# A change to a kernel

A Trainium2 kernel in raw Bass. Each change is traced through the code before it is run; then its result is given, and at the end why.

## The inputs

From the reference program:

~~~python
kernel_name = 'mk_vit_tower_d1_tok_img512_r4_b901d8'
~~~

The reference program's inputs, by name, type and shape:

~~~text
x: float32 [4, 3, 224, 224]
L0_tok_W: float32 [128, 48]
L0_tok_b: float32 [128]
L0_tok_cls: float32 [1, 1, 128]
L0_attn_Wq: float32 [128, 128]
L0_attn_bq: float32 [128]
L0_attn_Wk: float32 [128, 128]
L0_attn_bk: float32 [128]
L0_attn_Wv: float32 [128, 128]
L0_attn_bv: float32 [128]
L0_attn_Wa: float32 [1, 128]
L0_attn_ba: float32 [1]
L0_attn_Wb: float32 [1, 128]
L0_attn_bb: float32 [1]
L0_attn_cwq: float32 [128, 1, 4]
L0_attn_cbq: float32 [128]
L0_attn_cwk: float32 [128, 1, 4]
L0_attn_cbk: float32 [128]
L0_attn_cwv: float32 [128, 1, 4]
L0_attn_cbv: float32 [128]
L0_attn_norm_w: float32 [128]
L0_attn_Wg: float32 [128, 128]
L0_attn_bg: float32 [128]
L0_attn_Wo: float32 [128, 128]
L0_attn_bo: float32 [128]
L0_ffn_gfc1_w: float32 [128, 128]
L0_ffn_gfc1_b: float32 [128]
L0_ffn_gfc2_w: float32 [8, 128]
L0_ffn_gfc2_b: float32 [8]
L0_ffn_W1: float32 [512, 128]
L0_ffn_b1: float32 [512]
L0_ffn_W2: float32 [128, 512]
L0_ffn_b2: float32 [128]
L0_ffn_ln_g: float32 [128]
L0_ffn_ln_b: float32 [128]
L0_ffn_tv_W1: float32 [8, 512, 128]
L0_ffn_tv_b1: float32 [8, 512]
L0_ffn_tv_W2: float32 [8, 128, 512]
L0_ffn_tv_b2: float32 [8, 128]
L0_ffn_tv_ln_g: float32 [8, 128]
L0_ffn_tv_ln_b: float32 [8, 128]
~~~

## The kernel

This version passes the check below. Parts that the changes do not touch are left out, as marked.

~~~python
import concourse.bass as bass
from concourse import mybir
from contextlib import ExitStack
F32 = mybir.dt.float32
ALU = mybir.AluOpType
ACT = mybir.ActivationFunctionType
AX = mybir.AxisListType
NB = 4
IMG, PATCH = 224, 4
GRID = IMG // PATCH
TOK = GRID * GRID + 1
D = 128
C = 128
STEPS = -(-TOK // C)
LAST = TOK - C * (STEPS - 1)
PIX = 3 * PATCH * PATCH
KX = PIX + 3
TAPS = 4
HIST = TAPS - 1
LEVELS = 7
EPS = 1e-5
F = 512
FB = F // D
NE = 8
LN_MERGE = 0.03
GROUP = 4
GROUPS = STEPS // GROUP
UNITS = GROUPS + 1
def need(engine, semaphore, value):
    if not isinstance(value, int) or value > 0:
        engine.wait_ge(semaphore, value)
def apart(engine):
    engine.nop(nofuse=True)
def vit_tower(nc, x, tok_WT, tok_b, tok_cls, projections, biases, taps_kvq, norm_w, WoT, bo, gfc1_wT, gfc1_b, gfc2_wT, gfc2_b, W1, b1, W2, b2, ln_g, ln_b,
              tv_W1, tv_b1, tv_W2, tv_b2, tv_ln_g, tv_ln_b, out):
    ctx = ExitStack()
    with ctx:
        def sb(name, shape, dt=F32):
            return ctx.enter_context(nc.sbuf_tensor(name, shape, dt))
        def sem(name):
            return ctx.enter_context(nc.semaphore(name))
        ident = sb("ident", [D, D])
        ident4 = sb("ident4", [D, NB, D])
        ident0 = sb("ident0", [D, D])
        masks = sb("masks", [D, LEVELS, D // 2])
        mask_x = sb("mask_x", [D, KX])
        mask_1 = sb("mask_1", [D, KX])
        ones = sb("ones", [D, D])
        half_neg = sb("half_neg", [D, 4])
        half_pos = sb("half_pos", [D, 4])
        euler = sb("euler", [D, 8])
        We = sb("We", [D, D])
        SA = sb("SA", [D, 516])
        SB = sb("SB", [D, 512])
# ... lines 55 to 63 left out
        def tile(n, *shape):
            at = offset[0]
            offset[0] += n
            t = work[:, at:at + n]
            if len(shape) == 2:
                return t.rearrange("p (a c) -> p a c", a=shape[0])
            if len(shape) == 3:
                return t.rearrange("p (a b c) -> p a b c", a=shape[0], b=shape[1])
            return t
        xt = [tile(NB * C, NB, C) for _ in range(2)]
        XW = HIST + C
        xs = [tile(NB * XW, NB, XW) for _ in range(2)]
        rmat = tile(NB * KX, NB, KX)
# ... lines 77 to 80 left out
        qT = [tile(NB * D, NB, D) for _ in range(2)]
# ... lines 82 to 92 left out
        Y = [tile(NB * C, NB, C) for _ in range(2)]
        X = [tile(NB * C, NB, C) for _ in range(2)]
# ... lines 95 to 100 left out
        sq_q = tile(NB * D, NB, D)
# ... lines 102 to 108 left out
        attention_end = offset[0]
        stats1 = sb("stats1", [D, NB, 6])
        mv1 = sb("mv1", [D, NB, 2])
        var1e = sb("var1e", [D, NB])
        rstd1 = sb("rstd1", [D, NB])
        logit = sb("logit", [D, 8])
        expo = sb("expo", [D, 8])
        expo1 = sb("expo1", [D, 8])
        ab = sb("ab", [D, 8])
        ssk = sb("ssk", [D, NB])
        kn2 = sb("kn2", [D, NB])
        rk2 = sb("rk2", [D, NB])
        cneg = sb("cneg", [D, NB])
        knorm = sb("knorm", [D, NB])
        vsum = sb("vsum", [D, NB])
        vmean = sb("vmean", [D, NB])
        qn2e = [sb(f"qn2e{i}", [D, NB]) for i in range(2)]
        glast = sb("glast", [1, NB])
        gs = [sb(f"gs{i}", [D, 8]) for i in range(2)]
# ... lines 128 to 134 left out
        bank = [ctx.enter_context(nc.psum_tensor(f"bank{i}", [D, 512], F32)) for i in range(8)]
        blk_ps, X_ps, small_ps = bank[0], bank[2], bank[7]
        def by4(t):
            return t[:, :].rearrange("p (b c) -> p b c", b=NB)
        def by32(t):
            return t[:, 0:NB * 32].rearrange("p (b c) -> p b c", b=NB)
        def by64(t):
            return t[:, 0:NB * 64].rearrange("p (b c) -> p b c", b=NB)
        PRO = 7000
# ... lines 144 to 169 left out
        con = sem("con")
# ... lines 171 to 178 left out
        stats1_done = sem("stats1_done")
# ... lines 180 to 186 left out
        xs_ready = sem("xs_ready")
        xs_shifted = sem("xs_shifted")
        kvg_ps = sem("kvg_ps")
        kvg_ready = sem("kvg_ready")
        logit_ps = sem("logit_ps")
        logit_ready = sem("logit_ready")
        expo_ready = sem("expo_ready")
        expo1_ready = sem("expo1_ready")
        ab_ready = sem("ab_ready")
        q_ps = sem("q_ps")
        qT_ready = sem("qT_ready")
        kT_ps = sem("kT_ps")
        kT_ready = sem("kT_ready")
        alpha_ps = sem("alpha_ps")
        decay_ready = sem("decay_ready")
        glast_ready = sem("glast_ready")
        ssk_ready = sem("ssk_ready")
        kn2_ready = sem("kn2_ready")
        rk2_ready = sem("rk2_ready")
        cneg_ready = sem("cneg_ready")
        knorm_ready = sem("knorm_ready")
        vsum_ready = sem("vsum_ready")
        vmean_ready = sem("vmean_ready")
        vt_ready = sem("vt_ready")
        cdecay_ready = sem("cdecay_ready")
        kd_ready = sem("kd_ready")
        kk_ps = sem("kk_ps")
        kq_ps = sem("kq_ps")
        B_ready = sem("B_ready")
        P_ready = sem("P_ready")
        sqq_ready = sem("sqq_ready")
        qq_ps = sem("qq_ps")
        qn2_ready = sem("qn2_ready")
        g_ps = sem("g_ps")
        gs_ready = sem("gs_ready")
        gate_ready = sem("gate_ready")
        blk_ps_done = sem("blk_ps_done")
        blk_ready = sem("blk_ready")
        Xps_done = sem("Xps_done")
        Y5ps_done = sem("Y5ps_done")
        pairs_ready = sem("pairs_ready")
# ... lines 228 to 262 left out
        def half(t, b, k, second):
            m = 1 << k
            if b is None:
                return t.rearrange("p b (n h m) -> p b n h m", h=2, m=m)[:, :, :, second, :]
            return t[:, b, :].rearrange("p (n h m) -> p n h m", h=2, m=m)[:, :, second, :]
        def on(j, lag):
            return not isinstance(j, int) or 0 <= j + lag < STEPS
        first, last = -2, STEPS + 1
        LOOP = (4, STEPS - 3)
        assert (LOOP[1] - LOOP[0]) % 2 == 0
        def iterations(engine, body):
            for j in range(first, LOOP[0]):
                body(j, j % 2)
            with engine.Fori(LOOP[0], LOOP[1] - 1, 2) as j:
                body(j, 0)
                body(j + 1, 1)
            for j in range(LOOP[1], last + 1):
                body(j, j % 2)
        DVE_PRO = 15
        LE, LF, LI, LC, LH = 2, 1, 0, -1, -2
        X_FIRST = 4
        block = ctx.enter_context(nc.Block())
        def row1(v):
            return v.rearrange("(a n) -> a n", a=1)
        def col1(v):
            return v.rearrange("(p a) -> p a", a=1)
# ... lines 289 to 297 left out
        W_IN = 16 * len(weights_early)
        ffn = make_ffn(nc, ctx, sb, sem, work, locals())
        @block.sync
        def _(sp):
            sp.wait_ge(We_zero, 1)
            for dst, src in embedding:
                sp.dma_start(dst, src).then_inc(we_in, 16)
            for dst, src in weights_early[0::2]:
                sp.dma_start(dst, src).then_inc(w_in, 16)
            ffn["load"](sp)
            ffn["sync"](sp)
        @block.scalar
        def _(act):
# ... lines 311 to 315 left out
            def body(j, par):
# ... lines 317 to 344 left out
                if on(j, LC):
                    s = j + LC
                    act.wait_ge(qm_ps, s + 1)
                    act.wait_ge(gs_ready, s + 1)
                    need(act, o_ready, s)
                    for b in range(NB):
# ... lines 351 to 353 left out
                if on(j, LF):
                    s = j + LF
                    act.wait_ge(kvg_ready, NB * (s + 1))
                    need(act, kn2_ready, s)
                    for b in range(NB):
                        ins = nc.scalar.activation(sq[:, b, :], kvg[p][:, b, 0:D], ACT.Square, accum_out=ssk[:, b:b + 1])
                    ins.then_inc(ssk_ready, 1)
                    act.wait_ge(q_ps, s + 1)
                    need(act, qm_ps, s - 1)
                    nc.scalar.activation(qT[p], by4(bank[4]), ACT.Silu).then_inc(qT_ready, 1)
                    act.wait_ge(kT_ps, s + 1)
                    nc.scalar.copy(kT[p], by4(bank[3])).then_inc(kT_ready, 1)
                if on(j, LC):
                    s = j + LC
                    act.wait_ge(o_ready, s + 1)
                    need(act, ovar_ready, s)
                    for b in range(NB):
                        ins = nc.scalar.activation(sq_o[:, b, :], o[:, b, :], ACT.Square, accum_out=so2[:, b:b + 1])
                    ins.then_inc(so2_ready, 1)
                if on(j, LH):
# ... lines 374 to 402 left out
                if on(j, LE):
# ... lines 404 to 406 left out
                    need(act, q_ps, s - 1)
                    nc.scalar.copy(xs[par][64:64 + KX, :, 1:XW], xs[par][0:KX, :, 0:XW - 1]).then_inc(xs_shifted, 1)
            iterations(act, body)
            ffn["scalar"](act)
        @block.gpsimd
        def _(pool):
            nc.gpsimd.memset(ones[:, :], 1.0).then_inc(ones_set, 1)
            nc.gpsimd.memset(masks[:, :, :], 1.0).then_inc(ones_set, 1)
            nc.gpsimd.memset(half_neg[:, :], -0.5)
            nc.gpsimd.memset(half_pos[:, :], 0.5)
            nc.gpsimd.memset(euler[:, :], 2.718281828459045).then_inc(ones_set, 1)
            pool.wait_ge(ones_set, 3)
            nc.gpsimd.affine_select(out=ident[:, :], in_=ones[:, :], pattern=[[-1, D]], compare_op=ALU.is_equal,
                                    fill=0.0, base=0, channel_multiplier=1).then_inc(con, 1)
            pool.wait_ge(con, 1)
            nc.gpsimd.affine_select(out=ident0[:, :], in_=ident[:, :], pattern=[[1, D]], compare_op=ALU.is_gt,
                                    fill=0.0, base=0, channel_multiplier=0)
            for b in range(NB):
                nc.gpsimd.tensor_copy(ident4[:, b, :], ident[:, :])
            nc.gpsimd.affine_select(out=mask_1[:, :], in_=ones[:, 0:KX], pattern=[[1, KX]], compare_op=ALU.is_equal,
                                    fill=0.0, base=-(PIX + 1), channel_multiplier=0)
            nc.gpsimd.affine_select(out=mask_x[:, :], in_=ones[:, 0:KX], pattern=[[1, KX]], compare_op=ALU.not_equal,
                                    fill=0.0, base=-(PIX + 1), channel_multiplier=0)
            sel = ((selA, 3, 2), (selB, 1, 0))
            for t, low, high in sel:
                nc.gpsimd.affine_select(out=t[:, 0:64], in_=ones[0:TAPS, 0:64], pattern=[[0, 64]],
# ... lines 433 to 437 left out
            nc.gpsimd.affine_select(out=onehot1, in_=ones[0:1, :], pattern=[[1, D]],
                                    compare_op=ALU.is_equal, fill=0.0, base=-(PIX + 1), channel_multiplier=0).then_inc(con, 1)
            pool.wait_ge(con, 2)
            pool.wait_ge(zeroed, 1)
            pool.wait_ge(x_first_in, 16)
            pool.wait_ge(we_in, 16 * len(embedding))
            def level_masks():
                for k in range(LEVELS):
# ... lines 446 to 448 left out
                    nc.gpsimd.affine_select(out=v, in_=v, pattern=[[-2 * m, n], [0, m]], compare_op=ALU.is_ge,
                                            fill=0.0, base=-m, channel_multiplier=1).then_inc(con, 1)
                pool.wait_ge(con, 2 + LEVELS)
                for k in range(LEVELS):
# ... lines 453 to 455 left out
                    nc.gpsimd.affine_select(out=v, in_=v, pattern=[[2 * m, n], [0, m]], compare_op=ALU.is_ge,
                                            fill=0.0, base=2 * m - 1, channel_multiplier=-1).then_inc(con, 1)
            def body(j, par):
                p = 1 - par
                if on(j, LE):
# ... lines 461 to 465 left out
                    apart(pool)
                    nc.gpsimd.tensor_copy(xt[par][0:KX, :, :], xc[:, :, bass.ds(s * C, C)]).then_inc(xt_ready, 1)
                if on(j, LE):
                    s = j + LE
                    if not isinstance(s, int) or s > 0:
# ... lines 471 to 473 left out
                        apart(pool)
                        nc.gpsimd.tensor_copy(xs[par][0:KX, :, 0:HIST], xs[p][0:KX, :, C:XW]).then_inc(hist_ready, 1)
                    else:
                        nc.gpsimd.memset(xs[par][0:KX, :, 0:HIST], 0.0).then_inc(hist_ready, 1)
                if on(j, LH):
                    s = j + LH
                    pool.wait_ge(mv2_ready, s + 1)
                    need(pool, rstd2_ready, s)
                    apart(pool)
                    nc.gpsimd.tensor_scalar(var2e[:, :], mv2[:, :, 1], EPS, None, ALU.add).then_inc(var2e_ready, 1)
                    pool.wait_ge(var2e_ready, s + 1)
                    need(pool, ln2_kept, s)
                    nc.gpsimd.tensor_tensor(rstd2[:, :], var2e[:, :], half_neg[:, :], ALU.pow).then_inc(rstd2_ready, 1)
                if on(j, LF):
                    s = j + LF
                    pool.wait_ge(logit_ready, s + 1)
                    need(pool, expo1_ready, s)
                    nc.gpsimd.tensor_tensor(expo[:, :], euler[:, :], logit[:, :], ALU.pow).then_inc(expo_ready, 1)
                    pool.wait_ge(qT_ready, s + 1)
                    need(pool, qq_ps, s)
                    nc.gpsimd.tensor_tensor(sq_q, qT[p], qT[p], ALU.mult).then_inc(sqq_ready, 1)
                if on(j, LE):
                    s = j + LE
                    pool.wait_ge(mv1_ready, s + 1)
                    need(pool, rstd1_ready, s)
                    apart(pool)
                    nc.gpsimd.tensor_scalar(var1e[:, :], mv1[:, :, 1], EPS, None, ALU.add).then_inc(var1e_ready, 1)
                    pool.wait_ge(var1e_ready, s + 1)
                    need(pool, rmask_done, s)
                    nc.gpsimd.tensor_tensor(rstd1[:, :], var1e[:, :], half_neg[:, :], ALU.pow).then_inc(rstd1_ready, 1)
                    pool.wait_ge(rstd1_ready, s + 1)
                    need(pool, rb_ps, s)
                    nc.gpsimd.tensor_tensor(rmat, mask_x[:, :].unsqueeze(1).broadcast_to([D, NB, KX]),
                                            rstd1[:, :].unsqueeze(2).broadcast_to([D, NB, KX]), ALU.mult).then_inc(rmask_done, 1)
                    pool.wait_ge(rmask_done, s + 1)
                    nc.gpsimd.tensor_tensor(rmat, rmat, mask_1[:, :].unsqueeze(1).broadcast_to([D, NB, KX]),
                                            ALU.add).then_inc(rmat_ready, 1)
                if on(j, LF):
# ... lines 512 to 516 left out
                    nc.gpsimd.tensor_tensor(cdecay, decay, cneg[:, :].unsqueeze(2).broadcast_to([D, NB, C]),
                                            ALU.mult).then_inc(cdecay_ready, 1)
                if on(j, LC):
                    s = j + LC
# ... lines 521 to 553 left out
        def _(dve):
            done = [0]
            def step_done(ins):
                done[0] += 1
                ins.then_inc(pro_dve, 1)
                dve.wait_ge(pro_dve, done[0])
# ... lines 560 to 569 left out
            def fold_weights():
                dve.wait_ge(con, 2)
                dve.wait_ge(zeroed, 1)
                for t in X:
                    nc.vector.tensor_copy(t, ident4[:, :, :])
                dve.wait_ge(we_in, 16 * len(embedding))
                dve.wait_ge(w_in, W_IN)
                step_done(nc.vector.tensor_reduce(wsum[0:KX, :], We[0:KX, :], AX.X, ALU.add))
                step_done(nc.vector.tensor_scalar(wmean[0:KX, :], wsum[0:KX, :], 1.0 / D, None, ALU.mult))
                step_done(nc.vector.tensor_scalar(Wc[0:KX, :], We[0:KX, :], wmean[0:KX, :], None, ALU.subtract))
                step_done(nc.vector.tensor_scalar(Wo_T[:, :], nat[:, 0, :], nw_col, None, ALU.mult))
                step_done(nc.vector.tensor_copy(gfc1_T[:, :], nat[:, 1, :]))
                dve.wait_ge(pro_pe, 1)
                step_done(nc.vector.tensor_copy(WcT.rearrange("p (h c) -> p h c", h=2)[:, :, 0:KX],
                                                bank[3][:, 0:KX].unsqueeze(1).broadcast_to([D, 2, KX])))
                dve.wait_ge(pro_pe, 2)
                step_done(nc.vector.tensor_copy(fold[:, 0:512], bank[5][:, :]))
                step_done(nc.vector.tensor_copy(fold[:, 512:514], bank[6][:, 0:2]))
                for dst, taps in ((SA, bank[0]), (SB, bank[4])):
                    step_done(nc.vector.tensor_tensor(dst[:, 0:256], taps[:, 0:256], fold[:, 0:256], ALU.mult))
                    dst_q = dst[:, 386:514] if dst is SA else dst[:, 384:512]
                    step_done(nc.vector.tensor_tensor(dst_q, taps[:, 256:384], fold[:, 384:512], ALU.mult))
                step_done(nc.vector.tensor_tensor(SA[:, 0:256], bank[2][:, 0:256], SA[:, 0:256], ALU.add))
                step_done(nc.vector.tensor_tensor(SA[:, 386:514], bank[2][:, 256:384], SA[:, 386:514], ALU.add))
                nc.vector.memset(SA[64:128, 256:386], 0.0)
                nc.vector.tensor_copy(SA[0:64, 256:384], fold[0:64, 256:384])
                step_done(nc.vector.tensor_copy(SA[0:64, 384:386], fold[0:64, 512:514]))
                assert done[0] == DVE_PRO
            def body(j, par):
                p = 1 - par
                def new_blocks(k):
                    if not on(j, LI):
                        return
                    s = j + LI
                    dve.wait_ge(blk_ps_done, 6 * s + k)
                    need(dve, Xps_done, 6 * (s - 1) + k)
                    if k == 6:
                        nc.vector.tensor_copy(N6[64:128], by64(blk_ps)[64:128]).then_inc(blk_ready, 1)
                    elif k == 5:
                        for r in (32, 96):
                            ins = nc.vector.tensor_copy(N5[r:r + 32], by32(blk_ps)[r:r + 32])
                        ins.then_inc(blk_ready, 1)
                    else:
                        m = 1 << k
                        nc.vector.tensor_tensor(half(newblk[k], None, k, 0), by64(blk_ps).rearrange("p b (n m) -> p b n m", m=m),
                                                masks[:, k, :].unsqueeze(1).broadcast_to([D, NB, 64]).rearrange("p b (n m) -> p b n m", m=m),
                                                ALU.mult).then_inc(blk_ready, 1)
                def grow(k):
                    if not on(j, LI):
                        return
                    s = j + LI
                    dve.wait_ge(Xps_done, 6 * s + k)
                    x = half(X[par], None, k, 1)
                    nc.vector.tensor_tensor(x, by64(X_ps).rearrange("p b (n m) -> p b n m", m=1 << k), x, ALU.add).then_inc(X_ready, 1)
                    dve.wait_ge(X_ready, 5 * s + k + 1)
                    nc.vector.transpose(Y[par].rearrange("p b c -> p (b c)"), X[par].rearrange("p b c -> p (b c)")).then_inc(Y_ready, 1)
# ... lines 626 to 632 left out
                if on(j, LC):
                    s = j + LC
                    dve.wait_ge(km_ps, s + 1)
                    dve.wait_ge(gs_ready, s + 1)
                    dve.wait_ge(vt_ready, s + 1)
                    need(dve, z_ps, s)
# ... lines 639 to 689 left out
                if on(j, LE):
# ... lines 691 to 694 left out
                    for b in range(NB):
                        ins = nc.vector.bn_stats(stats1[:, b, :], by4(bank[1])[:, b, :])
                    ins.then_inc(stats1_done, 1)
                    dve.wait_ge(stats1_done, s + 1)
                    need(dve, var1e_ready, s)
                    apart(dve)
                    for b in range(NB):
                        ins = nc.vector.bn_aggr(mv1[:, b, :], stats1[:, b, :])
                    ins.then_inc(mv1_ready, 1)
                if on(j, LF):
                    s = j + LF
                    dve.wait_ge(expo_ready, s + 1)
                    need(dve, ab_ready, s)
                    nc.vector.tensor_scalar(expo1[:, :], expo[:, :], 1.0, None, ALU.add).then_inc(expo1_ready, 1)
                    dve.wait_ge(expo1_ready, s + 1)
                    need(dve, g_ps, s)
                    nc.vector.reciprocal(ab[:, :], expo1[:, :]).then_inc(ab_ready, 1)
                new_blocks(4)
                grow(4)
                if on(j, LC):
                    s = j + LC
                    dve.wait_ge(pz_ps, s + 1)
                    dve.wait_ge(QMs_ready, s + 1)
                    need(dve, og_ready, s)
                    need(dve, so2_ready, s)
                    nc.vector.tensor_tensor(o, by4(bank[6]), QMs, ALU.add).then_inc(o_ready, 1)
                new_blocks(5)
                if on(j, LF):
                    s = j + LF
                    dve.wait_ge(alpha_ps, s + 1)
                    need(dve, g_ps, s)
                    need(dve, cdecay_ready, s)
                    need(dve, glast_ready, s)
                    nc.vector.tensor_tensor_scan(decay.rearrange("p b c -> p (b c)"), bank[4][:, :],
                                                 ident4[:, :, :].rearrange("p b c -> p (b c)"), 0.0, ALU.mult, ALU.add).then_inc(decay_ready, 1)
                    dve.wait_ge(decay_ready, s + 1)
                    nc.vector.tensor_tensor(glast[:, :], decay[0:1, :, C - 1], ab[0:1, 0:4], ALU.mult).then_inc(glast_ready, 1)
                if on(j, LF):
                    s = j + LF
# ... lines 734 to 738 left out
                    need(dve, knorm_ready, s)
                    nc.vector.tensor_scalar(kn2[:, :], ssk[:, :], 1e-24, None, ALU.max).then_inc(kn2_ready, 1)
                    dve.wait_ge(vsum_ready, s + 1)
                    need(dve, vt_ready, s)
                    nc.vector.tensor_scalar(vmean[:, :], vsum[:, :], 1.0 / D, None, ALU.mult).then_inc(vmean_ready, 1)
                    dve.wait_ge(kn2_ready, s + 1)
                    nc.vector.reciprocal(rk2[:, :], kn2[:, :]).then_inc(rk2_ready, 1)
                    dve.wait_ge(rk2_ready, s + 1)
                    need(dve, cdecay_ready, s)
                    nc.vector.scalar_tensor_tensor(cneg[:, :], rk2[:, :], -1.0, ab[:, 4:8], ALU.mult, ALU.mult).then_inc(cneg_ready, 1)
                if on(j, LC):
                    s = j + LC
                    dve.wait_ge(so2_ready, s + 1)
                    need(dve, oscale_ready, s)
                    nc.vector.scalar_tensor_tensor(ovar[:, :], so2[:, :], 1.0 / D, qn2e[p][:, :], ALU.mult, ALU.add).then_inc(ovar_ready, 1)
                if on(j, LF):
                    s = j + LF
                    dve.wait_ge(qq_ps, s + 1)
                    need(dve, ovar_ready, s - 1)
                    nc.vector.tensor_scalar(qn2e[p][:, :], small_ps[:, 8:12], 1e-24, EPS, ALU.max, ALU.mult).then_inc(qn2_ready, 1)
                if on(j, LC):
                    s = j + LC
                    dve.wait_ge(dm_ps, s + 1)
                    for b in range(NB):
                        ins = nc.vector.scalar_tensor_tensor(state[:, b, :], state[:, b, :], gs[p][:, 4 + b:5 + b], by4(bank[5])[:, b, :],
                                                             ALU.mult, ALU.add)
                    ins.then_inc(state_ready, 1)
                new_blocks(6)
                if on(j, LC):
# ... lines 768 to 775 left out
                if on(j, LF):
# ... lines 777 to 779 left out
                    need(dve, blk_ps_done, 6 * (s - 1))
                    nc.vector.tensor_tensor(Bm[p], by4(bank[4]), cdecay, ALU.mult).then_inc(B_ready, 1)
                    dve.wait_ge(B_ready, s + 1)
                    nc.vector.tensor_tensor(pairs, Bm[p][:, :, 1:C:2], ident4[:, :, 0:C:2], ALU.mult).then_inc(pairs_ready, 1)
                    dve.wait_ge(pairs_ready, s + 1)
                    need(dve, X_reset, s - 1)
# ... lines 786 to 790 left out
                if on(j, LE):
# ... lines 792 to 796 left out
                    nc.vector.tensor_tensor(xs[par][0:KX, :, HIST:XW], by4(bank[1])[0:KX], xt[par][0:KX, :, :],
                                            ALU.mult).then_inc(xs_ready, 1)
                if on(j, LF):
                    s = j + LF
                    dve.wait_ge(kq_ps, s + 1)
                    need(dve, pz_ps, s - 1)
                    nc.vector.tensor_tensor(Pm[p], by4(bank[3]), cdecay, ALU.mult).then_inc(P_ready, 1)
                    dve.wait_ge(g_ps, s + 1)
                    need(dve, state_ready, s - 1)
                    need(dve, QMs_ready, s - 1)
                    nc.vector.tensor_copy(gs[p][:, :], small_ps[:, 16:24]).then_inc(gs_ready, 1)
            iterations(dve, body)
            ffn["vector"](dve)
        @block.tensor
        def _(pe):
# ... lines 812 to 816 left out
            def fold_weights():
                pe.wait_ge(w_in, W_IN)
                mm(bank[0][:, 0:384], selA, cwT, start=True, stop=True)
                mm(bank[4][:, 0:384], selB, cwT, start=True, stop=True)
                mm(bank[2][:, 0:384], onehot1, cb_row[:, 0:384], start=True, stop=True)
                pe.wait_ge(pro_dve, 3)
                tr(bank[3][:, 0:D], Wc, ident[:, :]).then_inc(pro_pe, 1)
                pe.wait_ge(pro_dve, 6)
                mm(bank[5][:, :], WcT, rhs_all[:, 0:512], start=True, stop=False)
                mm(bank[5][:, :], onehot2, bias_row[:, 0:512], start=False, stop=True)
                mm(bank[6][:, 0:2], WcT, rhs_all[:, 512:514], start=True, stop=False)
                mm(bank[6][:, 0:2], onehot2, bias_row[:, 512:514], start=False, stop=True).then_inc(pro_pe, 1)
                pe.wait_ge(pro_dve, DVE_PRO)
                pe.wait_ge(con, 2 + 2 * LEVELS)
            def body(j, par):
                p = 1 - par
                F_, I_, C_, H_, E_ = on(j, LF), on(j, LI), on(j, LC), on(j, LH), on(j, LE)
                s1, s0, c, h, e = j + LF, j + LI, j + LC, j + LH, j + LE
                def level_blocks(k):
                    if not I_:
                        return
                    if k <= 5:
                        pe.wait_ge(Y_ready, 5 * s0 + k)
                    else:
                        pe.wait_ge(Y5_ready, s0 + 1)
                    need(pe, blk_ready, 6 * s0 + k - 1)
                    if k >= 5:
                        apart(pe)
                    for b in range(NB):
                        if k < 5:
                            ins = mm(by64(blk_ps)[:, b], Bm[par][:, b, :], half(Y[par], b, k, 0), start=True, stop=True)
                        elif k == 5:
                            for r in (0, 64):
                                ins = mm(by32(blk_ps)[r + 32:r + 64, b], Bm[par][r:r + 32, b, r + 32:r + 64],
                                         Y[par][r:r + 32, b, r:r + 32], start=True, stop=True)
                        else:
                            ins = mm(by64(blk_ps)[64:128, b], Bm[par][0:64, b, 64:128], Y[par][0:64, b, 0:64], start=True, stop=True)
                    ins.then_inc(blk_ps_done, 1)
                def level_update(k):
                    if not I_:
                        return
                    pe.wait_ge(blk_ready, 6 * s0 + k)
                    if k == 6:
                        pe.wait_ge(X5_ready, s0 + 1)
                    if k >= 5:
                        apart(pe)
                    if k == 5:
                        for b in range(NB):
                            for r in (0, 64):
                                ins = mm(by32(bank[1])[r + 32:r + 64, b], X[par][r + 32:r + 64, b, r + 32:r + 64],
                                         N5[r + 32:r + 64, b, :], start=True, stop=True)
                        ins.then_inc(Y5ps_done, 1)
                    if k == 1:
                        need(pe, X6_ready, s0)
                    for b in range(NB):
                        if k < 5:
                            ins = mm(by64(X_ps)[:, b], newblk[k][:, b, :], half(X[par], b, k, 1), start=True, stop=True)
                        elif k == 5:
                            for r in (0, 64):
                                ins = mm(by32(X_ps)[r:r + 32, b], N5[r + 32:r + 64, b, :],
                                         X[par][r + 32:r + 64, b, r + 32:r + 64], start=True, stop=True)
                        else:
                            ins = mm(by64(X_ps)[0:64, b], N6[64:128, b, :], X[par][64:128, b, 64:128], start=True, stop=True)
                    ins.then_inc(Xps_done, 1)
                def kvg_rows(b):
                    t = bank[4 - b % 2]
                    mm(t[:, 0:386], xs[p][:, b, HIST:XW], SA[:, 0:386], start=True, stop=False)
                    mm(t[:, 0:256], xs[p][:, b, 1:1 + C], SB[:, 0:256], start=False, stop=True).then_inc(kvg_ps, 1)
# ... lines 885 to 892 left out
                if F_:
                    pe.wait_ge(xs_ready, s1 + 1)
                    pe.wait_ge(xs_shifted, s1 + 1)
                    need(pe, B_ready, s1)
                    kvg_rows(0)
# ... lines 898 to 913 left out
                if F_:
                    pe.wait_ge(kvg_ready, NB * s1 + 1)
                    kvg_rows(2)
                level_blocks(3)
# ... lines 918 to 923 left out
                if F_:
                    pe.wait_ge(kvg_ready, NB * s1 + 2)
                    kvg_rows(3)
                if F_:
                    pe.wait_ge(kvg_ready, NB * s1 + 3)
                    mm(bank[4][:, :], SA[:, 386:514], xs[p][:, :, HIST:XW], start=True, stop=False)
                    mm(bank[4][:, :], SB[:, 384:512], xs[p][:, :, 1:1 + C], start=False, stop=True).then_inc(q_ps, 1)
                level_blocks(4)
                if C_:
                    pe.wait_ge(Zn_ready, c + 1)
                    pe.wait_ge(QMs_ready, c + 1)
                    for b in range(NB):
                        ins = mm(by4(bank[6])[:, b, :], Pm[p][:, b, :], Zn[:, b, :], start=True, stop=True)
                    ins.then_inc(pz_ps, 1)
                level_update(4)
                if C_:
                    for b in range(NB):
                        ins = mm(by4(bank[5])[:, b, :], kd[p][:, b, :], Zn[:, b, :], start=True, stop=True)
                    ins.then_inc(dm_ps, 1)
                if F_:
                    pe.wait_ge(kvg_ready, NB * s1 + 4)
                    for b in range(NB):
                        ins = tr(by4(bank[3])[:, b, :], kvg[p][:, b, 0:D], ident[:, :])
                    ins.then_inc(kT_ps, 1)
                if F_:
                    pe.wait_ge(ab_ready, s1 + 1)
                    pe.wait_ge(qT_ready, s1 + 1)
                    for b in range(NB):
                        ins = mm(by4(bank[4])[:, b, :], ab[:, b:b + 1].broadcast_to([D, D]), ident0[:, :], start=True, stop=True)
                    ins.then_inc(alpha_ps, 1)
                level_blocks(5)
                if H_:
                    pe.wait_ge(hn_ready, h + 1)
                    if C_:
                        pe.wait_ge(o_ready, c + 1)
                    for b in range(NB):
                        ins = tr(by4(bank[6])[:, b, :], hn[:, b, :], ident[:, :])
                    ins.then_inc(hnT_ps, 1)
                if F_:
                    pe.wait_ge(sqq_ready, s1 + 1)
                    need(pe, gs_ready, s1)
                    for b in range(NB):
                        ins = mm(small_ps[:, 8 + b:9 + b], sq_q[:, b, :], ones[:, 0:1], start=True, stop=True)
                    ins.then_inc(qq_ps, 1)
                level_update(5)
                if F_:
                    pe.wait_ge(kT_ready, s1 + 1)
                    pe.wait_ge(decay_ready, s1 + 1)
                    for b in range(NB):
                        ins = mm(by4(bank[4])[:, b, :], kT[p][:, b, :], kT[p][:, b, :], start=True, stop=True)
                    ins.then_inc(kk_ps, 1)
                if F_:
                    for b in range(NB):
                        ins = mm(by4(bank[3])[:, b, :], kT[p][:, b, :], qT[p][:, b, :], start=True, stop=True)
                    ins.then_inc(kq_ps, 1)
                level_blocks(6)
                if H_:
                    pe.wait_ge(hnT_ready, h + 1)
                    if C_:
                        pe.wait_ge(state_ready, c + 1)
                    mm(bank[5][:, :], gfc1_T[:, :], hnT.rearrange("p b c -> p (b c)"), start=True, stop=True).then_inc(gf_ps, 1)
                if F_:
                    pe.wait_ge(glast_ready, s1 + 1)
                    pe.wait_ge(qn2_ready, s1 + 1)
                    for b in range(NB):
                        mm(small_ps[:, 16 + b:17 + b], decay[0:1, b, :], ab[0:1, b:b + 1], start=True, stop=True)
                    mm(small_ps[:, 20:24], ones[0:1, :], glast[:, :], start=True, stop=True).then_inc(g_ps, 1)
                level_update(6)
                if C_:
                    pe.wait_ge(og_ready, c + 1)
                    pe.wait_ge(state_ready, c + 1)
                    need(pe, relu_ready, h + 1)
                    for b in range(NB):
                        ins = tr(by4(bank[5])[:, b, :], og[:, b, :], ident[:, :])
                    ins.then_inc(ogT_ps, 1)
                if isinstance(j, int) and j == first:
                    fold_weights()
                if E_:
                    pe.wait_ge(rmat_ready, e + 1)
                    need(pe, Y5_ready, s0 + 1)
                    for b in range(NB):
                        ins = mm(by4(bank[1])[0:KX, b, :], rmat[:, b, :], ident[:, :], start=True, stop=True)
                    ins.then_inc(rb_ps, 1)
                if C_:
                    pe.wait_ge(ogT_ready, c + 1)
                    need(pe, hnT_ready, h + 1)
                    pe.wait_ge(o_ready, c + 1)
                    for b in range(NB):
                        ins = mm(by4(bank[6])[:, b, :], ogT[:, b, :], Wo_T[:, :], start=True, stop=True)
                    ins.then_inc(wo_ps, 1)
            iterations(pe, body)
            ffn["tensor"](pe)
def make_ffn(nc, ctx, sb, sem, work, A):
    bank, h1buf, ln2, ident, ones = A["bank"], A["h1buf"], A["ln2"], A["ident"], A["ones"]
    gate_sum, by4 = A["gate_sum"], A["by4"]
# ... lines 1019 to 1021 left out
    def tile(*shape):
        n = 1
        for k in shape:
            n *= k
        t = work[:, at[0]:at[0] + n]
        at[0] += n
        if len(shape) == 2:
            t = t.rearrange("p (a c) -> p a c", a=shape[0])
        if len(shape) == 3:
            t = t.rearrange("p (a b c) -> p a b c", a=shape[0], b=shape[1])
        return t
# ... lines 1033 to 1097 left out
    def row1(v):
        return v.rearrange("(a n) -> a n", a=1)
    def row(v):
        return v.partition_broadcast(D)
# ... lines 1102 to 1111 left out
    LOADED = 16 * len(loads)
# ... lines 1113 to 1129 left out
    def load(sp):
        for dst, src in loads:
            sp.dma_start(dst, src).then_inc(fw_in, 16)
    def sync(sp):
        def body(b, g, u, par, n, nxt, nxt2):
            sp.wait_ge(y_ready, u + 1)
            if n == GROUP:
                dst = out[b, bass.ds(g * (GROUP * C), GROUP * C), :].rearrange("(t p) d -> p t d", p=C)
                sp.dma_start(dst, y[par][:, :, :]).then_inc(y_out[par], 16)
            else:
                sp.dma_start(out[b, (STEPS - 1) * C:TOK, :], y[par][0:LAST, 0, :]).then_inc(y_out[par], 16)
        units(sp, body)
        sp.wait_ge(y_out[0], 16 * (NB * UNITS // 2))
        sp.wait_ge(y_out[1], 16 * (NB * UNITS // 2))
    def vector_early(dve):
        nc.vector.memset(merge_w[:, 0, :], LN_MERGE)
        nc.vector.memset(merge_w[0:1, 1, :], 1.0 - NE * LN_MERGE).then_inc(merge_set, 1)
    def tensor_early(pe):
        pe.wait_ge(merge_set, 1)
        pe.wait_ge(fw_in, LOADED)
        for i in range(2):
            t = bank[4][:, i * D:(i + 1) * D]
            nc.tensor.matmul(t, merge_w[:, 0, :], tvln[:, i, :], start=True, stop=False)
            ins = nc.tensor.matmul(t, merge_w[0:1, 1, :], ln_rows[:, i, :], start=False, stop=True)
        ins.then_inc(ln_ps, 1)
    def mix(dve, b, e, place, which=(0, 1)):
        if isinstance(place, int) and place == 0 and b >= 2:
            dve.wait_ge(out_ps, UNITS * (b - 1))
        ex = bass.ds(e, 1)
        for i in which:
            if not isinstance(place, int) or place > 0:
                step = 2 * NE * b + 2 * place if len(which) == 2 else NE * i + place
                dve.wait_ge(mix_step, step)
            t, tv, nat = ((w1T[b % 2], tv1, w1nat), (w2T[b % 2], tv2, w2nat))[i]
            nc.vector.scalar_tensor_tensor(t.rearrange("p a c -> p (a c)"), tv[:, ex, :, :].rearrange("p e a c -> p (e a c)"),
                                           g_all[:, b, ex], (nat[:, :, :] if isinstance(place, int) and place == 0 else t).rearrange("p a c -> p (a c)"),
                                           ALU.mult, ALU.add).then_inc(mix_step, 1)
    def vector(dve):
        def normed(b, g, u, par, n):
            need(dve, fhT_ps, u - 1)
            need(dve, fhnb_ready, u - 1)
            for t in range(n):
                s = g * GROUP + t
                st = ln2[:, bass.ds(s, 1), b, :].rearrange("p s m -> p (s m)")
                ins = nc.vector.tensor_scalar(fhn[par][:, t, :], h1buf[:, b, bass.ds(s, 1), :].rearrange("p s c -> p (s c)"),
                                              st[:, 0:1], st[:, 1:2], ALU.subtract, ALU.mult)
            ins.then_inc(fhn_ready, 1)
# ... lines 1177 to 1198 left out
        def image_start(b):
            if b + 1 < NB:
                mix(dve, b + 1, NE - 1, 0)
                mix(dve, b + 1, NE - 2, 1)
# ... lines 1203 to 1231 left out
        def cols_out(u, par, n):
            act.wait_ge(fhT_ps, u + 1)
            need(act, hid_ps, FB * (u - 1))
            nc.scalar.copy(ghT[par][:, 0:n, :], by4(bank[3])[:, 0:n, :]).then_inc(fhT_ready, 1)
        cols_out(0, 0, GROUP)
        act.wait_ge(b1_ready, 1)
        def body(b, g, u, par, n, nxt, nxt2):
            for f in range(FB):
                act.wait_ge(hid_ps, FB * u + f + 1)
                if f == 0:
                    need(act, out_ps, u)
                nc.scalar.activation(hid[f][:, 0:n * C], bank[(0, 1, 4, 5)[f]][:, 0:n * C], ACT.Relu, bias=b1mix[:, b, f:f + 1]).then_inc(hid_ready, 1)
            if nxt is not None:
                cols_out(u + 1, 1 - par, nxt[2])
        units(act, body)
    def gpsimd(pool):
        def biased(b, u, par, n):
            pool.wait_ge(fhn_ready, u + 1)
            need(pool, res_ready, u - 1)
            nc.gpsimd.tensor_tensor(fhnb[par][:, 0:n, :], fhn[par][:, 0:n, :], b2mix[:, b, :].unsqueeze(1).broadcast_to([D, n, D]), ALU.add).then_inc(fhnb_ready, 1)
# ... lines 1252 to 1273 left out
        mm, tr = nc.tensor.matmul, nc.tensor.transpose
        def to_cols(u, par, n):
            pe.wait_ge(fhn_ready, u + 1)
            need(pe, fhT_ready, u)
            for t in range(n):
                ins = tr(by4(bank[3])[:, t, :], fhn[par][:, t, :], ident[:, :])
            ins.then_inc(fhT_ps, 1)
# ... lines 1281 to 1297 left out
            def hidden(f):
                need(pe, hid_ready, FB * (u - 1) + f + 1)
                mm(bank[(0, 1, 4, 5)[f]][:, 0:n * C], w1[:, f, :], ghT[par][:, 0:n, :].rearrange("p t c -> p (t c)"), start=True, stop=True).then_inc(hid_ps, 1)
            def project(f):
                pe.wait_ge(hid_ready, FB * u + f + 1)
                if f == 0:
                    need(pe, res_ready, u)
                for t in range(n):
                    ins = mm(by4(bank[2])[:, t, :], hid[f][:, t * C:(t + 1) * C], w2[:, f, :], start=(f == 0 and t == 0),
                             stop=(f == FB - 1), skip_group_check=True)
                if f == FB - 1:
                    ins.then_inc(out_ps, 1)
# ... lines 1310 to 1322 left out
_INS = ['x'] + ['L0_tok_' + n for n in ('W', 'b', 'cls')] + ['projections', 'biases', 'taps'] + [
# ... lines 1324 to 1326 left out
_TRANSPOSED = ['L0_tok_W', 'L0_attn_Wo'] + [
    'L0_ffn_gfc1_w', 'L0_ffn_gfc2_w', 'L0_ffn_W1', 'L0_ffn_W2']
def patch_vectors(_np, pixels):
    x = _np.zeros((KX, NB, STEPS * C), pixels.dtype)
    x[0:PIX, :, 1:TOK] = pixels
    x[PIX, :, 1:TOK] = 1
    x[PIX + 1, :, 0:TOK] = 1
    x[PIX + 2, :, 0] = 1
    return x
def kernel(**inputs):
# ... lines 1337 to 1342 left out
    def attention(*names):
        return [_np.asarray(inputs['L0_attn_' + n]) for n in names]
# ... lines 1345 to 1348 left out
    for name in _INS:
# ... lines 1350 to 1361 left out
        args.append(nc.dram_tensor(f"in_{name}_dram", a.shape, _mybir.dt.from_np(a.dtype), kind="ExternalInput").ap())
    args.append(nc.dram_tensor("out_0_dram", (NB, TOK, D), _mybir.dt.float32, kind="ExternalOutput").ap())
# ... lines 1364 to 1367 left out
~~~

## The check

Each version is built for the chip and then run in the instruction-level simulator with its race detector on. The run must end, and the outputs must be finite and agree with the reference within bounds. A version can fail by a data race, a semaphore race, a deadlock, NaN or inf, wrong values, a read of memory that it has not written, or a refusal by the build. The simulator fills memory that was never written with NaN and refuses most reads of bytes that still belong to an earlier tile.

## Change 1, to the kernel above

~~~diff
--- before.py
+++ after.py
@@ -41,7 +41,7 @@
             return ctx.enter_context(nc.semaphore(name))
         ident = sb("ident", [D, D])
         ident4 = sb("ident4", [D, NB, D])
-        ident0 = sb("ident0", [D, D])
+        not_first = sb("not_first", [D, NB])
         masks = sb("masks", [D, LEVELS, D // 2])
         mask_x = sb("mask_x", [D, KX])
         mask_1 = sb("mask_1", [D, KX])
@@ -115,6 +115,8 @@
         expo = sb("expo", [D, 8])
         expo1 = sb("expo1", [D, 8])
         ab = sb("ab", [D, 8])
+        ab0 = sb("ab0", [D, NB])
+        ssq = sb("ssq", [D, NB])
         ssk = sb("ssk", [D, NB])
         kn2 = sb("kn2", [D, NB])
         rk2 = sb("rk2", [D, NB])
@@ -193,6 +195,7 @@
         expo_ready = sem("expo_ready")
         expo1_ready = sem("expo1_ready")
         ab_ready = sem("ab_ready")
+        ab0_ready = sem("ab0_ready")
         q_ps = sem("q_ps")
         qT_ready = sem("qT_ready")
         kT_ps = sem("kT_ps")
@@ -214,8 +217,8 @@
         kq_ps = sem("kq_ps")
         B_ready = sem("B_ready")
         P_ready = sem("P_ready")
-        sqq_ready = sem("sqq_ready")
-        qq_ps = sem("qq_ps")
+        qrows_ps = sem("qrows_ps")
+        ssq_ready = sem("ssq_ready")
         qn2_ready = sem("qn2_ready")
         g_ps = sem("g_ps")
         gs_ready = sem("gs_ready")
@@ -361,6 +364,11 @@
                     act.wait_ge(q_ps, s + 1)
                     need(act, qm_ps, s - 1)
                     nc.scalar.activation(qT[p], by4(bank[4]), ACT.Silu).then_inc(qT_ready, 1)
+                    act.wait_ge(qrows_ps, s + 1)
+                    need(act, qn2_ready, s)
+                    for b in range(NB):
+                        ins = nc.scalar.activation(sq_q[:, b, :], by4(bank[1])[:, b, :], ACT.Square, accum_out=ssq[:, b:b + 1])
+                    ins.then_inc(ssq_ready, 1)
                     act.wait_ge(kT_ps, s + 1)
                     nc.scalar.copy(kT[p], by4(bank[3])).then_inc(kT_ready, 1)
                 if on(j, LC):
@@ -419,8 +427,8 @@
             nc.gpsimd.affine_select(out=ident[:, :], in_=ones[:, :], pattern=[[-1, D]], compare_op=ALU.is_equal,
                                     fill=0.0, base=0, channel_multiplier=1).then_inc(con, 1)
             pool.wait_ge(con, 1)
-            nc.gpsimd.affine_select(out=ident0[:, :], in_=ident[:, :], pattern=[[1, D]], compare_op=ALU.is_gt,
-                                    fill=0.0, base=0, channel_multiplier=0)
+            nc.gpsimd.memset(not_first[:, :], 1.0)
+            nc.gpsimd.memset(not_first[0:1, :], 0.0)
             for b in range(NB):
                 nc.gpsimd.tensor_copy(ident4[:, b, :], ident[:, :])
             nc.gpsimd.affine_select(out=mask_1[:, :], in_=ones[:, 0:KX], pattern=[[1, KX]], compare_op=ALU.is_equal,
@@ -489,9 +497,6 @@
                     pool.wait_ge(logit_ready, s + 1)
                     need(pool, expo1_ready, s)
                     nc.gpsimd.tensor_tensor(expo[:, :], euler[:, :], logit[:, :], ALU.pow).then_inc(expo_ready, 1)
-                    pool.wait_ge(qT_ready, s + 1)
-                    need(pool, qq_ps, s)
-                    nc.gpsimd.tensor_tensor(sq_q, qT[p], qT[p], ALU.mult).then_inc(sqq_ready, 1)
                 if on(j, LE):
                     s = j + LE
                     pool.wait_ge(mv1_ready, s + 1)
@@ -709,6 +714,9 @@
                     dve.wait_ge(expo1_ready, s + 1)
                     need(dve, g_ps, s)
                     nc.vector.reciprocal(ab[:, :], expo1[:, :]).then_inc(ab_ready, 1)
+                    dve.wait_ge(ab_ready, s + 1)
+                    need(dve, alpha_ps, s)
+                    nc.vector.tensor_tensor(ab0[:, :], ab[:, 0:NB], not_first[:, :], ALU.mult).then_inc(ab0_ready, 1)
                 new_blocks(4)
                 grow(4)
                 if on(j, LC):
@@ -753,9 +761,9 @@
                     nc.vector.scalar_tensor_tensor(ovar[:, :], so2[:, :], 1.0 / D, qn2e[p][:, :], ALU.mult, ALU.add).then_inc(ovar_ready, 1)
                 if on(j, LF):
                     s = j + LF
-                    dve.wait_ge(qq_ps, s + 1)
+                    dve.wait_ge(ssq_ready, s + 1)
                     need(dve, ovar_ready, s - 1)
-                    nc.vector.tensor_scalar(qn2e[p][:, :], small_ps[:, 8:12], 1e-24, EPS, ALU.max, ALU.mult).then_inc(qn2_ready, 1)
+                    nc.vector.tensor_scalar(qn2e[p][:, :], ssq[:, :], 1e-24, EPS, ALU.max, ALU.mult).then_inc(qn2_ready, 1)
                 if on(j, LC):
                     s = j + LC
                     dve.wait_ge(dm_ps, s + 1)
@@ -861,6 +869,9 @@
                     if k >= 5:
                         apart(pe)
                     if k == 5:
+                        if F_:
+                            pe.wait_ge(ssq_ready, s1 + 1)
+                            apart(pe)
                         for b in range(NB):
                             for r in (0, 64):
                                 ins = mm(by32(bank[1])[r + 32:r + 64, b], X[par][r + 32:r + 64, b, r + 32:r + 64],
@@ -936,6 +947,13 @@
                         ins = mm(by4(bank[6])[:, b, :], Pm[p][:, b, :], Zn[:, b, :], start=True, stop=True)
                     ins.then_inc(pz_ps, 1)
                 level_update(4)
+                if F_:
+                    pe.wait_ge(qT_ready, s1 + 1)
+                    if E_:
+                        pe.wait_ge(stats1_done, e + 1)
+                    for b in range(NB):
+                        ins = tr(by4(bank[1])[:, b, :], qT[p][:, b, :], ident[:, :])
+                    ins.then_inc(qrows_ps, 1)
                 if C_:
                     for b in range(NB):
                         ins = mm(by4(bank[5])[:, b, :], kd[p][:, b, :], Zn[:, b, :], start=True, stop=True)
@@ -945,13 +963,13 @@
                     for b in range(NB):
                         ins = tr(by4(bank[3])[:, b, :], kvg[p][:, b, 0:D], ident[:, :])
                     ins.then_inc(kT_ps, 1)
+                level_blocks(5)
                 if F_:
-                    pe.wait_ge(ab_ready, s1 + 1)
+                    pe.wait_ge(ab0_ready, s1 + 1)
                     pe.wait_ge(qT_ready, s1 + 1)
                     for b in range(NB):
-                        ins = mm(by4(bank[4])[:, b, :], ab[:, b:b + 1].broadcast_to([D, D]), ident0[:, :], start=True, stop=True)
+                        ins = tr(by4(bank[4])[:, b, :], ab0[:, b:b + 1].broadcast_to([D, D]), ident[:, :])
                     ins.then_inc(alpha_ps, 1)
-                level_blocks(5)
                 if H_:
                     pe.wait_ge(hn_ready, h + 1)
                     if C_:
@@ -959,12 +977,6 @@
                     for b in range(NB):
                         ins = tr(by4(bank[6])[:, b, :], hn[:, b, :], ident[:, :])
                     ins.then_inc(hnT_ps, 1)
-                if F_:
-                    pe.wait_ge(sqq_ready, s1 + 1)
-                    need(pe, gs_ready, s1)
-                    for b in range(NB):
-                        ins = mm(small_ps[:, 8 + b:9 + b], sq_q[:, b, :], ones[:, 0:1], start=True, stop=True)
-                    ins.then_inc(qq_ps, 1)
                 level_update(5)
                 if F_:
                     pe.wait_ge(kT_ready, s1 + 1)
@@ -984,7 +996,8 @@
                     mm(bank[5][:, :], gfc1_T[:, :], hnT.rearrange("p b c -> p (b c)"), start=True, stop=True).then_inc(gf_ps, 1)
                 if F_:
                     pe.wait_ge(glast_ready, s1 + 1)
-                    pe.wait_ge(qn2_ready, s1 + 1)
+                    pe.wait_ge(ab_ready, s1 + 1)
+                    need(pe, gs_ready, s1)
                     for b in range(NB):
                         mm(small_ps[:, 16 + b:17 + b], decay[0:1, b, :], ab[0:1, b:b + 1], start=True, stop=True)
                     mm(small_ps[:, 20:24], ones[0:1, :], glast[:, :], start=True, stop=True).then_inc(g_ps, 1)
@@ -1000,9 +1013,12 @@
                     fold_weights()
                 if E_:
                     pe.wait_ge(rmat_ready, e + 1)
+                    if F_:
+                        pe.wait_ge(ssq_ready, s1 + 1)
                     need(pe, Y5_ready, s0 + 1)
-                    for b in range(NB):
-                        ins = mm(by4(bank[1])[0:KX, b, :], rmat[:, b, :], ident[:, :], start=True, stop=True)
+                    apart(pe)
+                    for b in range(NB):
+                        ins = tr(by4(bank[1])[0:KX, b, :], rmat[:, b, :], ident[:, :])
                     ins.then_inc(rb_ps, 1)
                 if C_:
                     pe.wait_ge(ogT_ready, c + 1)
~~~

### Trace

**Step 1. The diff in order.**
- `ident0` [128,128] goes; `not_first` [D,NB] comes.
- `ab0` and `ssq`, both [D,NB], are new.
- Semaphores: `ab0_ready`, `qrows_ps` and `ssq_ready` are added; `sqq_ready` and `qq_ps` are removed.
- ACT: Square of `bank[1]` into `sq_q`, with `accum_out=ssq`.
- Pool prologue: two memsets of `not_first` replace the `ident0` select.
- Pool body: the `sq_q` product and its `qT_ready`/`qq_ps` waits go.
- DVE: `ab0 = ab * not_first`; `qn2e` now reads `ssq` instead of `small_ps`.
- PE `level_update(5)`: waits `ssq_ready` before writing `bank[1]`.
- PE: four transposes of `qT[p]` into `bank[1]` after `level_update(4)`.
- PE: alpha moves behind `level_blocks(5)` and becomes a transpose of broadcast `ab0`.
- PE: the `small_ps[:, 8:12]` matmuls go; the g block waits `ab_ready` and `gs_ready`.
- PE: `rmat` goes through `tr`, with an `ssq_ready` wait and a nop.

**Step 2. Values of alpha.** The old matmul gave out[m,n] = ab[n,b]·ident0[n,n], with column 0 zeroed. The new transpose gives out[m,n] = ab0[n,b], and `ab0` has partition 0 times 0.0. Both are alpha[n] for n>0 and 0 at n=0. `ab` is the reciprocal of expo+1, so it is finite for finite logits. The scan still restarts at column 0 of each image. The values agree.

**Step 3. Values of the q norm.** `qT` is [feature, image, token]. Before, squares were summed over the feature partitions, leaving tokens on partitions. Now the transpose puts tokens on partitions and features on the free axis, and `accum_out` adds over 128 features. The result is again [token, image]. Clamp and scale are unchanged.

**Step 4. `rmat`.** `rmat[:, b, :]` is [128,51]; both forms give its transpose, [51,128], in `bank[1][0:KX]`. Input and PSUM are fp32, as the Trainium skill's page on PSUM asks of a transpose (input dtype written uncast). Each group is 128 columns, 512 bytes, inside one 2 KiB bank. A transpose clears written-bits of the bank, but no accumulation is open in `bank[1]` then: Y5 matmuls are each `start=True, stop=True`.

**Step 5. Is `not_first` well ordered?** Two Pool memsets overlap on partition 0 with no wait between them. Could the 1.0 land last? Partition 0 belongs to Q7 core 0 for both, and the skill's GPSIMD page says a core takes instruction N+1 after its share of N; its warning is about a different core's partitions. The DVE read follows `dve.wait_ge(con, 2)`, posted by a later Pool instruction, just as for the `ident4` copies. The core share settles the overlap; the detector's treatment of it remains a small risk.

**Step 6. Owners of `bank[1]`, middle trip j=10.** Here e=12, s1=11, s0=10, c=9. The embedding product for e=12 is written in unprinted PE lines; DVE reads it with `bn_stats` and posts `stats1_done`=13. The transposes wait `stats1_done` 13 and `qT_ready` 12. ACT reads after `qrows_ps` 12 and posts `ssq_ready` 12. Y5 matmuls wait `ssq_ready` 12. `rmat` waits `ssq_ready` 12 and `Y5_ready` 11. DVE reads rows 0:51 and posts `xs_ready`. Every change of owner has a wait, so no two engines share the bank.

**Step 7. First and last trips of that bank.** At j=-2 only E runs; `F_` is false, so no `ssq_ready` wait is made. At j=-1, F s=0 and E e=1: the transposes wait `stats1_done` 2; there is no Y5; `rmat` waits `ssq_ready` 1. At j=STEPS-2, E is off and F is at its last step. The transposes follow `xs_ready` STEPS, waited before `kvg_rows(0)`, so the last rb read is over. The previous trip's Y5 read was waited by that trip's `rmat` block. At j=STEPS-1 F is off; the preceding `level_update(5)` already waited the last `ssq_ready`.

**Step 8. Can the waits form a cycle?** PE at the transposes needs `qT_ready`; ACT posts it after `q_ps`, which PE posted before `level_blocks(4)`. ACT then holds `kT` behind `qrows_ps`; PE issues the transposes before the kT transposes and needs no kT in between. ACT's `need(act, qn2_ready, s)` asks for the previous trip. DVE's `qn2` needs `ssq_ready` and, ahead of it, `so2_ready`. ACT posts `so2_ready` after kT and `o_ready`; PE's kT comes after `dm_ps`, and `pz_ps` comes earlier. `stats1_done` precedes `new_blocks(4)` on DVE. No cycle appears.

**Step 9. Alpha moved.** `level_blocks(5)` needs `Y_ready` from `grow(4)`, which does not depend on this trip's alpha. DVE issues `new_blocks(5)` before its `alpha_ps` wait. `ab0` is posted before `new_blocks(4)`. `bank[4]` still holds q until `qT_ready`, which alpha waits; kk still waits `decay_ready`. Its order is covered by those lines.

**Step 10. Reuse of small buffers.** `ab0` is rewritten after `need(dve, alpha_ps, s)`. `ssq` and `sq_q` are rewritten after `qn2_ready` s, whose DVE instruction read `ssq` after ACT finished. `qT[p]` is reused after `qm_ps`, later on PE than the transposes. `ab` is reused after `g_ps`, and alpha no longer reads it.

**Step 11. Removed waits.** g no longer waits `qn2_ready`; that instruction no longer reads `small_ps`. `gs_ready` s1 still orders the previous copy of columns 16:24, and `ab_ready` with `glast_ready` covers the inputs. Did `qn2_ready` also protect `qn2e` for `ovar`? The write at j=10 (s=11) is read at j=12. ACT at j=11 waits `qn2_ready` 12 and posts `ssq_ready` 13, which DVE waits. For s=STEPS-1 no such ACT trip exists, yet DVE waits `gs_ready` STEPS at j=STEPS, posted by a later DVE instruction. DVE is strict FIFO, and the skill's VectorE page says one intervening op already removes the stale read. Many intervene.

**Step 12. Legality and unseen parts.** Pool touches only SBUF; ACT reads fp32 PSUM; PE takes SBUF operands, and a step-0 [D,D] view of an `ab` column was already a stationary operand. SBUF falls by roughly 0.5 KiB, and one semaphore is added net. Left-out parts of body, scalar, vector and tensor could use `ident0` or `bank[1]`; no printed line still uses `ident0`.

**Step 13. Forecast.** No printed line yields a fault. The riskiest new access is the q transpose into `bank[1]`, closed by `pe.wait_ge(stats1_done, e + 1)` before it and `pe.wait_ge(ssq_ready, s1 + 1)` after. The residual doubts are the overlapping memsets and the last `qn2e` read under the race detector. A pass is expected.

Verdict before the run: it passes the check (chance of passing: 80 in 100).

### Result

The version failed with a data race.

~~~text
RaceCondition: Single-core race (core 0)
WRITE(not_first) without proper synchronization with prior op WRITE(not_first) which is Pool instruction #12, but this WRITE is only synchronized with Pool instructions through #11.
Prior Instruction I-1341 :  PL Memset wait:S[con]>=1 out=[dt.float32@not_first_set:[[4, 128], [1, 4]]] mode=Const constant=1065353216 
Current Instruction I-1342 :  PL Memset out=[dt.float32@not_first_set:[[4, 1], [1, 4]]] mode=Const constant=0 
~~~

## Trying a fix

The message reports write after write on `not_first`: the second memset, I-1342 (one partition, constant 0), is synchronized with Pool only through #11, while the first, I-1341 (128 partitions, constant 1065353216, that is 1.0), is Pool #12. The only wait shown, `S[con]>=1`, belongs to I-1341 and covers the `ident` select. Change 1 brought in both lines and put `not_first[0:1, :]` inside `not_first[:, :]` with no increment or wait between them. Step 5 raised the pair but cleared it by core share; the detector asks for a semaphore. A repair must order the writes or make each element be written once. One select from `ones`, already waited by `ones_set` 3, does the latter and leaves the `con` and `ones_set` counts alone. The other printed prologue memsets do not overlap unordered like this.

~~~diff
--- before.py
+++ after.py
@@ -428,6 +428,6 @@
                                     fill=0.0, base=0, channel_multiplier=1).then_inc(con, 1)
             pool.wait_ge(con, 1)
-            nc.gpsimd.memset(not_first[:, :], 1.0)
-            nc.gpsimd.memset(not_first[0:1, :], 0.0)
+            nc.gpsimd.affine_select(out=not_first[:, :], in_=ones[:, 0:NB], pattern=[[0, NB]], compare_op=ALU.is_gt,
+                                    fill=0.0, base=0, channel_multiplier=1)
             for b in range(NB):
                 nc.gpsimd.tensor_copy(ident4[:, b, :], ident[:, :])
~~~

The select's affine value is the partition number: partition 0 fails `is_gt` and takes 0.0, while partitions 1 to 127 keep 1.0. There is one write and hence no pair to order. DVE still sees it through `dve.wait_ge(con, 2)`, posted by a later Pool instruction, and no count changes. The remaining risk is a second fault, hidden because the run stopped in the prologue: the new `bank[1]` sharing or a left-out use of `sq_q`. A pass is likelier. Chance of passing: 80 in 100.

The patched version passed the check.

The run confirms that the unordered pair of writes was the only fault the check found. The patched version was not run on a chip. The patch cures the fault: `not_first` is written once, with 0.0 on partition 0 and 1.0 elsewhere, and no wait is added. It gives up no part of the change. The other hunks passed together with it, and no run tested any of them alone.

## Why change 1 failed

The rule is one that the run shows: Pool queue order alone does not count as synchronization between two Pool writes that overlap. Before the change, `ident0` was written by a single select after `pool.wait_ge(con, 1)`, so no such pair existed.

On a chip, both memsets start at partition 0, so the first core serves that partition in both. The different-core hazard does not arise; harm is unlikely but not settled.

The trace in hindsight. Step 5 found the exact pair and closed it wrongly: "The core share settles the overlap". The warning on the Trainium skill's GPSIMD page concerns partitions that a different core wrote. The step turned it into a guarantee that two writes by one core need no semaphore, which the race detector does not accept. The step itself left the detector's treatment as "a small risk", and step 13 repeated the doubt but forecast a pass. Its sentence "No printed line yields a fault" is false, since both memsets are printed.

The printed code showed the gap. Neither memset has `.then_inc`, and nothing stands between them. Elsewhere Pool waits between dependent instructions: `pool.wait_ge(rmask_done, s + 1)` stands between the two writes of `rmat`, and `pool.wait_ge(con, 2 + LEVELS)` between the two rounds of masks.

Step 4 also says more than its page: "A transpose clears written-bits of the bank" is stated there for transposes of 1- or 2-byte elements, whatever their flag, and these are fp32. Its conclusion stands without that sentence, because no accumulation is open in `bank[1]`. The counts of step 12 hold: the tensors' contents shrink by 512 bytes less 48, or 464 bytes per partition, and three semaphores are added for two removed.

To carry over. When a change initialises a buffer with a full Pool write and then a partial one over it, look for a semaphore wait or an explicit drain between the two, even if both start at the same partition. This check counts the overlap of two Pool writes as a race without a wait or an explicit drain between them.
